# A change to a kernel

A Trainium2 kernel in Tile. Each change is traced through the code before it is run; then its result is given, and at the end why.

## The inputs

From the reference program:

~~~python
kernel_name = 'mk_adj_preln_d2_adj_512_122af1'
def setup_inputs(seed: int = 0):
    np.random.seed(seed)
    _w = jnp.asarray
    def _rec_inputs():
        import jax
        import jax.numpy as jnp
        _gk = jax.random.key(seed)
        x = -0.0002928 + 1 * jax.random.normal(jax.random.fold_in(_gk, 1), (3327, 512), jnp.float32)
        _a = jax.random.bernoulli(jax.random.fold_in(_gk, 2), 0.00480914, (3327, 3327))
        _a = jnp.logical_or(_a, jnp.swapaxes(_a, -1, -2))
        _a = jnp.logical_or(_a, jnp.eye(3327, dtype=bool))
        _af = _a.astype(jnp.float32)
        _af = _af * jax.random.uniform(jax.random.fold_in(_gk, 3), (3327, 3327), jnp.float32, 0.05, 5.41998)
        adj = _af
        return x, adj
    x, adj = _rec_inputs()
    def _L0_gnn_setup():
        import jax, jax.numpy as jnp
        import numpy as np
        N = 8192
        D = 512
        key = jax.random.key(seed)
        ks = jax.random.split(key, 6)
        s = 1.0 / np.sqrt(D)
        return {'x': jax.random.normal(ks[0], (N, D), jnp.float32), 'spatial_encoding': jax.random.normal(ks[1], (N, N), jnp.float32), 'edge_encoding': jax.random.normal(ks[2], (N, N), jnp.float32), 'Wq': jax.random.normal(ks[3], (D, D), jnp.float32) * s, 'bq': jnp.zeros((D,), jnp.float32), 'Wk': jax.random.normal(ks[4], (D, D), jnp.float32) * s, 'bk': jnp.zeros((D,), jnp.float32), 'Wv': jax.random.normal(ks[5], (D, D), jnp.float32) * s, 'bv': jnp.zeros((D,), jnp.float32)}
    _L0_gnn_all = _L0_gnn_setup()
    _L0_gnn_in = {k: v for k, v in _L0_gnn_all.items() if k in ('Wq', 'bq', 'Wk', 'bk', 'Wv', 'bv', )}
    del _L0_gnn_all
    def _L1_gnn_setup():
        import jax, jax.numpy as jnp
        import numpy as np
        N = 4096
        D_IN = 512
        D_OUT = 512
        key = jax.random.key(seed)
        k1, k2, k3 = jax.random.split(key, 3)
        X = jax.random.normal(k1, (N, D_IN), dtype=jnp.float32)
        A = jax.random.uniform(k2, (N, N), dtype=jnp.float32)
        W = jax.random.normal(k3, (D_OUT, D_IN), dtype=jnp.float32) * (1.0 / np.sqrt(D_IN))
        return {'X': X, 'A': A, 'W': W}
    _L1_gnn_all = _L1_gnn_setup()
    _L1_gnn_in = {k: v for k, v in _L1_gnn_all.items() if k in ('W', )}
    del _L1_gnn_all
    return {
        "x": x,
        "adj": adj,
        "L0_gnn_Wq": _L0_gnn_in["Wq"],
        "L0_gnn_bq": _L0_gnn_in["bq"],
        "L0_gnn_Wk": _L0_gnn_in["Wk"],
        "L0_gnn_bk": _L0_gnn_in["bk"],
        "L0_gnn_Wv": _L0_gnn_in["Wv"],
        "L0_gnn_bv": _L0_gnn_in["bv"],
        "L1_gnn_W": _L1_gnn_in["W"],
    }
~~~

## The kernel

This version passes the check below. Parts that the changes do not touch are left out, as marked.

~~~python
import itertools
import math
from contextlib import ExitStack, contextmanager
import concourse.bass as bass
import concourse.tile as tile
from concourse import mybir
from concourse.masks import make_identity
from concourse._compat import with_exitstack
F32 = mybir.dt.float32
AF = mybir.ActivationFunctionType
ALU = mybir.AluOpType
AX = mybir.AxisListType
P = 128
BW = 512
# ... lines 15 to 17 left out
ORDER = ("p5", "p1", "p6", "p7", "p2", "p3", "p4")
B_OF = {"p1": "B11", "p2": "B21", "p3": "B22", "p4": "T4", "p5": "T1", "p6": "T2", "p7": "T3"}
A_OF = {"p1": "A11", "p2": "A12", "p3": "S4", "p4": "A22", "p5": "S1", "p6": "S2", "p7": "S3"}
SUMS = ("S3", "S1", "S2", "S4")
HALF = 13
PAIRS = 6
STRIPS = (0, 14)
HT = (7, 6)
H = tuple(n * P for n in HT)
Q = tuple(n * P // 2 for n in HT)
# ... lines 28 to 41 left out
):
    nc = tc.nc
    N = out.shape[0]
    NP, D = x.shape
    DC = D // P
    NT = NP // P
    scale = 1.0 / math.sqrt(D)
    E = D // 2
# ... lines 50 to 56 left out
    banks = ctx.enter_context(tc.tile_pool(name="banks", bufs=1, space=bass.MemoryType.PSUM))
    def large(k, shape, name):
        return arena.tile(shape, F32, name=name, tag=f"large{k}")
    def mid(k, shape, name):
        return arena.tile(shape, F32, name=name, tag=f"mid{k}")
    def half(k, shape, name):
        return arena.tile(shape, F32, name=name, tag=f"half{k}")
    def bank(k, name):
        return banks.tile([P, BW], F32, name=name, tag=f"bank{k}")
    def ring(*slots):
        turn = itertools.cycle(slots)
        def take(shape, name):
            kind, k = next(turn)
            return kind(k, shape, name)
        return take
    @contextmanager
    def in_order(*engines):
        traced = nc.cur_bb.bb.instructions
        before = traced[-1]
        yield
        begin = next(k for k in reversed(range(len(traced))) if traced[k] is before) + 1
        last = {}
        for ins in traced[begin:]:
            if ins.engine in engines:
                if ins.engine in last:
                    tc.add_manual_dep(ins, last[ins.engine].name,
                                      mybir.DependencyInfo(mybir.DependencyClass.NoSync, mybir.DependencyReason.DATA),
                                      reason="in_order")
                last[ins.engine] = ins
    const = ctx.enter_context(tc.tile_pool(name="const", bufs=1))
    dram = ctx.enter_context(tc.tile_pool(name="dram", bufs=1, space=bass.MemoryType.DRAM))
    small = ctx.enter_context(tc.tile_pool(name="small", bufs=4))
    ident = const.tile([P, P], F32, name="ident")
    make_identity(nc, ident)
    mhalf = const.tile([P, 1], F32, name="mhalf")
    nc.vector.memset(mhalf, -0.5)
    ones = const.tile([P, 1], F32, name="ones")
    nc.vector.memset(ones, 1.0)
    pad = const.tile([P, 1], F32, name="pad")
    nc.vector.memset(pad, 0.0)
    if N < NP:
        nc.gpsimd.affine_select(pad, pad, pattern=[[0, 1]], compare_op=ALU.is_gt, fill=-1000.0,
                                base=N - (NT - 1) * P, channel_multiplier=-1)
    padding = const.tile([P, 1], F32, name="padding")
    nc.vector.tensor_scalar(padding, pad, -1e-3, None, op0=ALU.mult)
    bq_sb = const.tile([P, DC], F32, name="bq_sb")
    nc.sync.dma_start(bq_sb, bq)
    tot = const.tile([P, NT], F32, name="tot")
    E_AT = {"A12": 0, "A22": 1, "A11": 2, "S1": 3, "S3": 4, "S2": 5, "S4": 6}
    qd = dram.tile([P, DC, NP], F32, name="qd")
    pd = [[dram.tile([P, len(E_AT), H[s]], F32, name=f"p{s}_{t}") for t in range(HALF)] for s in range(2)]
    sumd = [[dram.tile([P, len(SUMS), H[s]], F32, name=f"sum{s}_{t}") for t in range(HALF)] for s in range(2)]
    totd = dram.tile([1, NP], F32, name="totd")
    x1d = [dram.tile([P, D], F32, name=f"x1d{i}") for i in range(NT)]
    rowd = [[dram.tile([P, D], F32, name=f"row{g}_{i}") for i in range(NT)] for g in range(3)]
    t2d = [[dram.tile([P, 4, P], F32, name=f"t2{g}_{t}") for t in range(PAIRS + 1)] for g in range(3)]
# ... lines 113 to 120 left out
        yield nc.vector.tensor_sub(b[7], b[2], b[5])
    def diagonal(a, r0, c0):
        lo, hi = max(r0, c0), min(r0 + P, c0 + a.shape[-1])
        return (slice(lo - c0, hi - c0), ident[:, lo - r0 : hi - r0]) if lo < hi else None
    def norm(src):
        st = small.tile([P, 6], F32, name="st")
        nc.vector.bn_stats(st, src)
        mv = small.tile([P, 2], F32, name="mv")
        nc.vector.bn_aggr(mv, st)
        ve = small.tile([P, 1], F32, name="ve")
# ... lines 131 to 139 stand in the diff
    B = {"m1": 0, "p2": 2, "p3": 3, "p5": 4, "p6": 5, "p7": 6, "p4": 7}
    hp = [large(k, [P, 7, 2, n * P], f"hp{k}") for k, (_, n) in enumerate(PACKS)]
    def h_of(t, product, c):
        k = next(k for k, (a, n) in enumerate(PACKS) if a <= t < a + n)
        o = (t - PACKS[k][0]) * P
        return hp[k][:, A[product], c, o : o + P]
    def psum_ring(*ks):
        turn = itertools.cycle(ks)
        return lambda name: bank(next(turn), name)
    x_bank, y_bank, z_bank, tp_bank = psum_ring(0, 1), psum_ring(2, 3), psum_ring(4, 5), psum_ring(6, 7)
    class Chain:
        before = None
        def __init__(self, product, first, more, last):
            X, Y, Z = x_bank("X"), y_bank("Y"), z_bank("Z")
            product(Y, "m1", True)
            first(0, Y, -1)
            product(Z, "p5", True)
            first(3, Z, -1)
            product(X, "p2", True)
            more(0, X)
            product(Y, "p6", False)
            first(1, Y, -1)
            Chain.finish()
            product(Z, "p3", False)
            more(1, Z)
            product(Y, "p7", False)
            more(3, Y)
            def rest():
                product(Y, "p4", False)
                first(2, Y, 1)
                last()
            Chain.before = rest
        @staticmethod
        def finish():
            if Chain.before:
                Chain.before()
            Chain.before = None
    x_ring = ring(*((mid, k) for k in range(10, 15)), (half, 13), (half, 14))
    n_ring = ring(*((mid, k) for k in range(4)))
    def load_x(i, queue=nc.sync):
        xt = x_ring([P, D], "xt")
        queue.dma_start(xt, x[i * P : (i + 1) * P])
        return xt
    order = [(k, t + y * HALF) for k in TURN for t in range(PACKS[k][0], sum(PACKS[k])) for y in range(2)]
    first = {i: load_x(i, nc.scalar) for _, i in order[:6]}
    def blocks(slots, name):
        return [b[:, k] for b in (half(j, [P, 2, 2, E], name) for j in slots) for k in range(2)]
    w_q, w_k = ([half(k, [P, 2, D], name) for k in slots] for name, slots in (("wq", (0, 1)), ("wk", (2, 3))))
# ... lines 188 to 191 left out
    u = const.tile([P, DC], F32, name="u")
    ps = [bank(k, "mm") for k in range(DC)]
# ... lines 194 to 197 left out
    for r in range(DC):
        for z in range(2):
            nc.scalar.mul(M[2 * (r // 2) + z][:, r % 2], ps[r][:, z * E : (z + 1) * E], scale)
    pu = bank(4, "pu")
    for r in range(DC):
        for c in range(DC):
            nc.tensor.matmul(pu[:, r : r + 1], w_k[c // 2][:, c % 2, r * P : (r + 1) * P], bq_sb[:, c : c + 1],
                             start=c == 0, stop=c == DC - 1)
    nc.vector.tensor_scalar(u, pu[:, :DC], scale, None, op0=ALU.mult)
    for _ in four_differences(M):
        pass
    nc.scalar.mul(M[0], M[0], -1.0)
    def h_transposed(k):
# ... lines 211 to 219 stand in the diff
                nc.tensor.transpose(pt[:, c], ht[:, c * P : (c + 1) * P], ident)
            w = slice((i % HALF - a) * P, (i % HALF - a + 1) * P)
            if i < HALF:
                nc.scalar.copy(hp[k][:, 0:2, :, w], pt.rearrange("p (a c) e -> p a c e", a=2))
            else:
                nc.scalar.copy(hp[k][:, 2, :, w], pt[:, 2:4])
                nc.vector.tensor_add(hp[k][:, 3, :, w], hp[k][:, 2, :, w], pt[:, 0:2])
                nc.vector.tensor_add(hp[k][:, 5, :, w], hp[k][:, 0, :, w], pt[:, 0:2])
        nc.vector.tensor_add(hp[k][:, 4], hp[k][:, 3], hp[k][:, 0])
        nc.vector.tensor_add(hp[k][:, 6], hp[k][:, 1], hp[k][:, 4])
    def project_q(k):
        a, n = PACKS[k]
        w = n * P
        qs = [half(8 + j, [P, 2, BW], "qs") for j in range(4)]
        def chain(o):
# ... lines 235 to 238 left out
            def first(j, ps, sign):
                d = 2 * (j % 2) + o
                nc.scalar.activation(qs[j][:, o, :w], ps[:, :w], AF.Identity, bias=u[:, d : d + 1], scale=float(sign))
            def more(j, ps):
                nc.vector.tensor_add(qs[j][:, o, :w], qs[j][:, o, :w], ps[:, :w])
            def last():
                if o == 1:
                    for j in range(4):
                        y, z = divmod(j, 2)
                        i = (y * HALF + a) * P
                        nc.gpsimd.dma_start(qd[:, 2 * z : 2 * z + 2, i : i + w], qs[j][:, :, :w])
            Chain(product, first, more, last)
# ... lines 251 to 253 left out
    for k, then in itertools.zip_longest(TURN, TURN[1:]):
        if then is not None:
# ... lines 256 to 258 left out
    g_rings = ring(*((mid, k) for k in range(4))), ring(*((mid, k) for k in range(4, 8)))
    o_ring = ring((mid, 8), (mid, 9))
    e_ring = ring((mid, 10), (mid, 11))
    acc_ring = ring((mid, 13), (mid, 14))
    q_slots = ((0, 14, 1, 2, 3, 4, 5, 6), (7, 14, 8, 9, 10, 11, 12, 13))
    def queries(n):
        s, q = groups[n]
        wd = Q[s]
# ... lines 267 to 272 left out
    def more_queries(n, qt):
        wd = Q[groups[n][0]]
        qt += [half(k, [P, 2, Q[0]], "qt")[:, :, :wd] for k in q_slots[n % 2][4:]]
        for _ in four_differences(qt):
# ... lines 277 to 279 left out
    def adjacency(s, q, t):
        wd, c = Q[s], q * Q[s]
        g = [take([P, 2, Q[0]], f"g{k}")[:, :, :wd] for k, take in enumerate(g_rings)]
        for k in range(2):
            r0, c0 = (k * HALF + t) * P, STRIPS[s] * P
# ... lines 285 to 287 left out
    class Pair:
        def __init__(self, n, t):
            self.n, self.t = n, t
            self.s, self.q = groups[n]
            self.wd, self.c = Q[self.s], self.q * Q[self.s]
            self.g = adjacency(self.s, self.q, t)
        def to(self, dst):
            return dst[self.s][self.t][:, :, self.c : self.c + self.wd]
        def sum_of_adjacency(self, m):
            g, t, s = self.g, self.t, self.s
            if m == 0:
                self.o = o_ring([P, 2, Q[0]], "o")[:, :, : self.wd]
# ... lines 300 to 302 left out
            for k, y in parts:
                d = diagonal(o, (k * HALF + t) * P, STRIPS[s] * P + y * H[s] + self.c)
                if d:
                    nc.vector.tensor_add(o[:, d[0]], o[:, d[0]], d[1])
            if m == 1:
                nc.gpsimd.dma_start(self.to(sumd)[:, 0:2], self.o)
        def multiply(self, qt):
            wd, g = self.wd, self.g
            a = [g[0][:, 0], g[0][:, 1], g[1][:, 0], g[1][:, 1]]
            def product(ps, name, start):
                for k in range(2):
                    nc.tensor.matmul(ps[:, :wd], h_of(self.t, name, k), qt[B[name]][:, k], start=start and k == 0,
                                     stop=k == 1, skip_group_check=True)
            def first(n, ps, sign):
                nc.vector.scalar_tensor_tensor(a[n], a[n], 2.0, ps[:, :wd], op0=ALU.mult,
                                               op1=ALU.add if sign > 0 else ALU.subtract)
                if n == 2:
                    nc.scalar.activation(g[1], g[1], AF.Exp, **({"bias": pad} if self.t == HALF - 1 else {}))
                    nc.gpsimd.dma_start(self.to(pd)[:, 0:2], g[1])
                beside[{0: 0, 3: 1, 1: 3, 2: 4}[n]]()
            def more(n, ps):
                nc.vector.tensor_add(a[n], a[n], ps[:, :wd])
                if n == 1:
                    nc.scalar.activation(g[0], g[0], AF.Exp)
                beside[{0: 2, 1: 5, 3: 6}[n]]()
            Chain(product, first, more, lambda: None)
        def s3(self):
            self.e = e_ring([P, 2, Q[0]], "e")[:, :, : self.wd]
            nc.vector.tensor_add(self.e[:, 0], self.g[0][:, 0], self.g[0][:, 1])
        def s1(self):
            s1 = self.g[0][:, 1]
            nc.vector.tensor_add(s1, s1, self.g[1][:, 1])
            nc.gpsimd.dma_start(self.to(pd)[:, 2:4], self.g[0])
        def s2(self):
# ... lines 337 to 345 stand in the diff
            if self.t == 0 and m == 0:
                Pair.acc = acc_ring([P, 2, Q[0]], "acc")[:, :, : self.wd]
            acc, new = Pair.acc, self.last if m else self.g[0][:, 1]
            if self.t == 0:
# ... lines 350 to 359 stand in the diff
                return
            lower, upper = acc[:1, 0], acc[:1, 1]
            nc.vector.tensor_copy(upper, Pair.second[:1, : self.wd])
            nc.vector.tensor_sub(lower, ps[:1, : self.wd], upper)
            c0 = STRIPS[self.s] * P
# ... lines 365 to 370 stand in the diff
            pairs[k] = Pair(*steps[k])
    def beside_of(k):
        def on(j, what, *args):
            if 0 <= j < len(steps):
                getattr(pairs[j], what)(*args)
        def difference():
            if k < len(steps) and steps[k][1] >= 6:
                next(more_of, None)
        return (
            lambda: (on(k - 2, "s4"), on(k - 2, "gather", 0)),
            lambda: (on(k - 1, "s3"), on(k - 2, "gather", 1)),
            lambda: on(k + 1, "sum_of_adjacency", 0),
            lambda: on(k + 1, "sum_of_adjacency", 1),
            lambda: (on(k - 2, "total", 0), difference()),
            lambda: (on(k - 2, "total", 1), on(k - 1, "s1")),
            lambda: on(k - 1, "s2"),
        )
    coming = queries(0)
    for _ in more_queries(0, coming):
# ... lines 390 to 392 left out
    for m in range(2):
        pairs[0].sum_of_adjacency(m)
    more_of = iter(())
    with in_order(*(e.engine for e in (nc.vector, nc.tensor, nc.gpsimd, nc.sync))):
        for k, (n, t) in enumerate(steps):
            if t == 0:
                qt = coming
            fetch(k + 2)
            if t == 2 and n + 1 < len(groups):
                coming = queries(n + 1)
                more_of = more_queries(n + 1, coming)
            beside = beside_of(k)
            pairs[k].multiply(qt)
        k = len(steps)
        beside = beside_of(k)
# ... lines 408 to 419 stand in the diff
            nc.vector.tensor_sub(other, tot[:, NT - 2 : NT - 1], tot[:, NT - 1 :])
            nc.vector.scalar_tensor_tensor(tot[:, NT - 1 :], other, padding, tot[:, NT - 1 :], op0=ALU.mult, op1=ALU.add)
        within = small.tile([P, NT], F32, name="within")
        nc.vector.tensor_scalar(within, tot, SMALL, None, op0=ALU.is_ge)
        good = small.tile([P, NT], F32, name="good")
        nc.vector.scalar_tensor_tensor(good, tot, LARGE, within, op0=ALU.is_le, op1=ALU.mult)
        most = small.tile([P, 2], F32, name="most")
        nc.vector.tensor_reduce(most[:, 0:1], tot, axis=AX.X, op=ALU.max)
        nc.vector.tensor_reduce(most[:, 1:2], tot, axis=AX.X, op=ALU.min)
        ps = bank(ROLE["p8"], "p8")
# ... lines 430 to 436 stand in the diff
        nc.vector.scalar_tensor_tensor(one[:, 3:4], one[:, 2:3], RATIO, one[:, 1:2], op0=ALU.mult, op1=ALU.is_ge)
        nc.vector.scalar_tensor_tensor(one[:, 3:4], one[:, 0:1], NT * P - 0.5, one[:, 3:4], op0=ALU.is_ge, op1=ALU.mult)
        nc.vector.tensor_scalar(bad, one[:, 3:4], 0.5, None, op0=ALU.is_lt)
    sd = const.tile([P, NT], F32, name="sd")
    rs = const.tile([P, NT], F32, name="rs")
    def weights(src):
        w = [half(k, [P, 2, D], "w") for k in (12, 13)]
# ... lines 444 to 458 stand in the diff
    def other_weights():
        wv_w1.append(weights(w1T))
    parts = {}
    def view(k, j):
        if k not in parts:
            n = PACKS[k][1]
            parts[k] = large(k, [P, n, 4, Q[0]], f"part{k}")
        return parts[k][:, j]
    def turns(*views):
        turn = itertools.cycle(views)
# ... lines 469 to 475 stand in the diff
        free = [view(k, j)[:, 2 * m : 2 * m + 2] for k, j in ((2, 2), (3, 0), (3, 1), (3, 2)) for m in range(2)]
        free = [f.rearrange("p a w -> p (a w)") for f in free] + [mid(k, [P, H[0]], f"ct{k}") for k in range(10)]
        for s in range(2):
# ... lines 479 to 485 stand in the diff
    out_ring = ring((half, 12), (half, 13), *spare[3:])
    xr_last = ring(*((half, k) for k in (4, 5, 6, 7)), (mid, 10), (mid, 11))
    out_last = ring((half, 12), (half, 13), *spare[2:], (half, 14))
    def left(g, s, what, t):
        js = [HALF - 1] if t is None else [t, t + PAIRS]
        a = a_ring().rearrange("p a w -> p (a w)")[:, : len(js) * H[s]].rearrange("p (k w) -> p k w", k=len(js))
        for k, j in enumerate(js):
            if g == 0:
                nc.sync.dma_start(a[:, k], pd[s][j][:, E_AT[what], :])
                continue
            if what in SUMS:
                nc.sync.dma_start(a[:, k], sumd[s][j][:, SUMS.index(what), :])
                continue
            y, z = int(what[1]) - 1, int(what[2]) - 1
            r0, c0 = (z * HALF + j) * P, STRIPS[s] * P + y * H[s]
            nc.sync.dma_start(a[:, k], adjT[r0 : r0 + P, c0 : c0 + H[s]])
            d = diagonal(a[:, k], r0, c0)
# ... lines 503 to 505 left out
    class Right:
        def __init__(self, g, r, t):
            self.g, self.r = g, r
            self.its = (HALF - 1,) if t is None else (t, t + PAIRS)
            self.n = len(self.its)
            self.t2 = t2d[g][PAIRS if t is None else t]
        def rows(self, dst, h, z):
            for k, i in enumerate(self.its):
                src = rowd[self.g][h * HALF + i]
                nc.sync.dma_start(dst[:, k], src if z is None else src[:, z * E : (z + 1) * E])
        def load(self):
            n, r = self.n, self.r
            self.b = b_ring([P, 8, P], "b")
            self.own = self.b[:, 0 : 2 * n].rearrange("p (k z) e -> p k (z e)", k=n)
            if r in ("p5", "p6"):
                self.two = r_ring([P, 2, D], "rows")[:, :n]
                self.rows(self.two, 0, None)
            if r in ("p7", "p4"):
                self.one = r_ring([P, 2, E], "rows")[:, :n]
                if r == "p7":
                    self.rows(self.one, 1, 1)
                else:
                    nc.sync.dma_start(self.one, self.t2[:, 0 : 2 * n].rearrange("p (k z) e -> p k (z e)", k=n))
            if r != "p5":
                self.rows(self.own, *{"p1": (0, 0), "p6": (1, 1), "p7": (0, 1), "p2": (1, 0), "p3": (1, 1), "p4": (1, 0)}[r])
        def make(self):
            own, r = self.own, self.r
# ... lines 533 to 543 left out
    class Step:
        def __init__(self, g, r, s, t, right):
            self.g, self.r, self.s, self.t, self.right = g, r, s, t, right
        def load(self):
            self.a = left(self.g, self.s, A_OF[self.r], self.t)
        def sums(self):
            if self.t is None:
                return
            self.o = o_ring3()[:, :, : Q[self.s]]
            four_sums(self.o, self.a.rearrange("p k y w -> p (k y) w"))
        def multiply(self, ps):
            a, b, w = self.a, self.right.b, Q[self.s]
            if self.t is None:
                for k, (y, z) in enumerate(((0, 0), (0, 1), (1, 0), (1, 1))):
                    nc.tensor.matmul(ps[("p2", "p3", "p4", "p8")[k]][:, :w], b[:, z], a[:, 0, y],
                                     start=k == 3, stop=True)
                return
            o = self.o
            for r, i, m in (
                ("p1", 0, a[:, 0, 0]), ("p6", 5, o[:, 2]), ("p7", 6, o[:, 0]), ("p5", 4, o[:, 1]),
                ("p2", 2, a[:, 1, 0]), ("p3", 3, o[:, 3]), ("p4", 7, a[:, 1, 1]),
            ):
                nc.tensor.matmul(ps[r][:, :w], b[:, i], m, start=self.t == 0,
                                 stop=self.t == PAIRS - 1 and r in ("p1", "p5", "p6", "p7"))
    def gather(ct, r, s, ps):
        hw, qw = H[s], Q[s]
        def region(y, z):
            return [ct[y][2 * z + k] for k in range(2)]
        place = {"p5": (1, 1), "p1": (0, 0)}.get(r)
        if place:
            to = region(*place)
        else:
            to = [cts["to"][k][:, :hw] for k in range(2)]
        p = {k: v[:, :qw] for k, v in ps.items()}
        lo, hi = slice(0, qw), slice(qw, hw)
        r11, r12, r21, r22 = region(0, 0), region(0, 1), region(1, 0), region(1, 1)
        def settle(w):
            for k in range(2):
                if r == "p6":
                    nc.vector.tensor_sub(r12[k][:, w], to[k][:, w], r11[k][:, w])
                elif r == "p7":
                    nc.vector.tensor_add(r21[k][:, w], to[k][:, w], r12[k][:, w])
                    nc.vector.tensor_sub(r12[k][:, w], r22[k][:, w], r12[k][:, w])
                    nc.vector.tensor_sub(r22[k][:, w], r21[k][:, w], r22[k][:, w])
                elif not place:
                    into = {"p2": r11, "p3": r12, "p4": r21}[r]
                    nc.vector.tensor_add(into[k][:, w], into[k][:, w], to[k][:, w])
        c11, c12, c21, c22 = to[0][:, lo], to[1][:, lo], to[0][:, hi], to[1][:, hi]
        nc.scalar.copy(c11, p["p1"])
        nc.vector.tensor_sub(c22, p["p6"], c11)
        nc.vector.tensor_add(c21, c22, p["p7"])
        nc.vector.tensor_sub(c12, c22, p["p5"])
        nc.vector.tensor_sub(c22, c21, p["p5"])
        nc.vector.tensor_add(c11, c11, p["p2"])
        nc.vector.tensor_sub(c12, p["p3"], c12)
        if r == "p4" and s == 1:
# ... lines 600 to 665 stand in the diff
        o = (out_ring if spot is None else out_last)([P, D], "r")
        nc.scalar.activation(o[:, c0:c1], pt[:, c0:c1], AF.Relu, scale=sd[:, i : i + 1])
        nc.vector.tensor_add(o[:, c0:c1], o[:, c0:c1], xr[:, c0:c1])
        store(out[i * P : i * P + n, c0:c1], o[:n, c0:c1], n)
    every = (*range(PAIRS), None)
    rights = {(g, r, t): Right(g, r, t) for g in range(3) for r in ORDER for t in every}
    steps = [Step(g, r, s, t, rights[g, r, t]) for g in range(3) for r in ORDER for s in range(2) for t in every]
    between = {}
    def number_of(g, r, s, t):
        return ((g * len(ORDER) + r) * 2 + s) * len(every) + t
    def at(k, what, *args):
        between.setdefault(k, []).append((what, args))
    early = []
    for g in range(3):
        for n, r in enumerate(ORDER):
# ... lines 681 to 737 stand in the diff
def general_kernel(
    ctx: ExitStack,
    tc: tile.TileContext,
    x: bass.AP,
    adj: bass.AP,
    adjT: bass.AP,
    wq: bass.AP,
    wk: bass.AP,
    wvT: bass.AP,
    bq: bass.AP,
    bv: bass.AP,
    w1T: bass.AP,
    out: bass.AP,
):
    nc = tc.nc
    N, D = x.shape
    DC = D // P
    NT = (N + P - 1) // P
    NB = (N + BW - 1) // BW
    TB = BW // P
    scale = 1.0 / math.sqrt(D)
    def rows(i):
        return min(P, N - i * P)
    def width(b):
        return min(BW, N - b * BW)
    def tiles_of(b):
        return range(b * TB, min(NT, (b + 1) * TB))
# ... lines 765 to 767 left out
    def load(dst, src, n):
        for a, z in pieces(n):
            nc.sync.dma_start(dst[a:z], src[a:z])
    def store(dst, src, n):
        for a, z in pieces(n):
            nc.gpsimd.dma_start(dst[a:z], src[a:z])
    const = ctx.enter_context(tc.tile_pool(name="const", bufs=1))
    held = ctx.enter_context(tc.tile_pool(name="held", bufs=1))
    work = ctx.enter_context(tc.tile_pool(name="work", bufs=2))
    psum = ctx.enter_context(tc.tile_pool(name="psum", bufs=2, space=bass.MemoryType.PSUM))
    dram = ctx.enter_context(tc.tile_pool(name="dram", bufs=1, space=bass.MemoryType.DRAM))
# ... lines 779 to 786 left out
    def h1(i):
        b, t = divmod(i, TB)
        return qh[b][: rows(i), :, t * P : (t + 1) * P]
    x1d = [dram.tile([rows(i), D], F32, name=f"x1d{i}") for i in range(NT)]
    def layernorm(dst, src, n):
        st = work.tile([P, 6], F32, name="st")
        nc.vector.bn_stats(st[:n], src)
        mv = work.tile([P, 2], F32, name="mv")
# ... lines 795 to 797 left out
        rstd = work.tile([P, 1], F32, name="rstd")
        nc.gpsimd.tensor_tensor(rstd[:n], ve[:n], mhalf[:n], op=ALU.pow)
        nc.vector.tensor_scalar(dst, src, mv[:n, 0:1], rstd[:n], op0=ALU.subtract, op1=ALU.mult)
    with tc.tile_pool(name="kv", bufs=1) as kv:
        hT = [kv.tile([P, DC, width(b)], F32, name=f"hT{b}") for b in range(NB)]
        v = [kv.tile([P, D], F32, name=f"v{i}") for i in range(NT)]
        with tc.tile_pool(name="proj", bufs=1) as proj:
            def load_x(i):
                xt = proj.tile([P, D], F32, name="xt", bufs=4)
# ... lines 807 to 815 left out
            bv_sb = proj.tile([P, D], F32, name="bv_sb")
# ... lines 817 to 832 left out
            def h_transposed(b):
                for i in tiles_of(b):
                    n, t = rows(i), i % TB
                    xt = first[i] if b == 0 else load_x(i)
# ... lines 837 to 841 left out
            def project(b):
                wd = width(b)
# ... lines 844 to 866 left out
        S = {}
        def scores(i):
# ... lines 869 to 872 left out
            for c in range(NB):
                wd = width(c)
# ... lines 875 to 877 left out
            xt = work.tile([P, D], F32, name="xr")
            load(xt[:n], x[i * P : i * P + n], n)
            for c in range(NB):
                wd = width(c)
# ... lines 882 to 889 left out
            sums = work.tile([P, NB], F32, name="sums")
            for c in range(NB):
                wd = width(c)
                nc.scalar.activation(ch[c][:n, :wd], ch[c][:n, :wd], AF.Exp, bias=nmx[:n],
                                     accum_out=sums[:n, c : c + 1])
            tot = work.tile([P, 1], F32, name="tot")
            nc.vector.reduce_sum(tot[:n], sums[:n], axis=AX.X)
            rs = work.tile([P, 1], F32, name="rs")
# ... lines 898 to 913 left out
        def attend(i):
            n = rows(i)
            _, xt, rs = S[i]
# ... lines 917 to 937 left out
    with tc.tile_pool(name="conv", bufs=1) as conv:
# ... lines 939 to 941 left out
        dg = [conv.tile([P, 1], F32, name=f"dg{i}") for i in range(NT)]
        sd = [conv.tile([P, 1], F32, name=f"sd{i}") for i in range(NT)]
        def chunk(j, b, diagonal):
            m, wd = rows(j), width(b)
# ... lines 946 to 957 left out
        def temp(b, axt):
# ... lines 959 to 965 left out
        waiting = None
        for b in range(NB):
            wd = width(b)
            acc = [psum.tile([P, BW], F32, name="mm", bufs=4) for _ in range(DC)]
            for j in range(NT):
# ... lines 971 to 975 left out
                if j == 1 and waiting:
                    temp(*waiting)
# ... lines 978 to 982 left out
        for b in range(NB):
            its = tiles_of(b)
            acc = [psum.tile([P, D], F32, name="mm", bufs=4) for _ in its]
            res = []
            for i in its:
                xr = conv.tile([P, D], F32, name="x1", bufs=8)
                load(xr, x1d[i], rows(i))
                res.append(xr)
            for j in range(NT):
# ... lines 992 to 997 left out
                if j == 1 and waiting:
                    temp(*waiting)
# ... lines 1000 to 1006 left out
def kernel(x, adj, L0_gnn_Wq, L0_gnn_bq, L0_gnn_Wk, L0_gnn_bk, L0_gnn_Wv, L0_gnn_bv, L1_gnn_W):
# ... lines 1008 to 1035 left out
    for name, a in ins.items():
        arrays[f"in_{name}_dram"] = a
        args.append(nc.dram_tensor(f"in_{name}_dram", a.shape, mybir.dt.from_np(a.dtype), kind="ExternalInput").ap())
    out = nc.dram_tensor("out_dram", x.shape, F32, kind="ExternalOutput").ap()
    with tile.TileContext(nc) as tc:
        with tc.tile_pool(name="flag", bufs=1) as flag:
# ... lines 1042 to 1048 left out
~~~

## The check

Each version is built for the chip and then run in the instruction-level simulator with its race detector on. The run must end, and the outputs must be finite and agree with the reference within bounds. A version can fail by a data race, a semaphore race, a deadlock, NaN or inf, wrong values, a read of memory that it has not written, or a refusal by the build. The simulator fills memory that was never written with NaN and refuses most reads of bytes that still belong to an earlier tile. Tile gives a tile its slot at its first write; tiles of one tag take their slots in the order in which the code first writes them, while other ready work may be reordered; a deadlock over slots is found when the kernel is built. The race detector takes semaphore waits and drains, with what follows from them, as order. Queue order serves between TensorE's matmuls and transposes, except in the row-tile case below; on another engine it does not order a compute instruction's write after an earlier compute instruction's read, whatever the distance. It also counts as data races, when nothing orders them, two engines on one PSUM bank and 32-partition quadrant, reads included; two matmuls from different row tiles of one tiling mode into one bank and quadrant; and two Pool instructions in which different Q7 cores both read or both write the same 16 partitions, the cores being counted from each operand's start partition. A wait on an engine's compute instruction covers its earlier compute instructions. Most reads of SBUF or PSUM bytes last written under another tensor's name are refused, padding included.

## Change 1, to the kernel above

~~~diff
--- before.py
+++ after.py
@@ -131,9 +131,11 @@
         nc.vector.tensor_scalar(ve, mv[:, 1:2], EPS, None, op0=ALU.add)
         rstd = small.tile([P, 1], F32, name="rstd")
         nc.gpsimd.tensor_tensor(rstd, ve, mhalf, op=ALU.pow)
-        nb = small.tile([P, 1], F32, name="nb")
-        nc.vector.scalar_tensor_tensor(nb, mv[:, 0:1], -1.0, rstd, op0=ALU.mult, op1=ALU.mult)
-        return rstd, nb
+        def bias():
+            nb = small.tile([P, 1], F32, name="nb")
+            nc.vector.scalar_tensor_tensor(nb, mv[:, 0:1], -1.0, rstd, op0=ALU.mult, op1=ALU.mult)
+            return nb
+        return rstd, bias
     PACKS = ((0, 4), (4, 3), (7, 3), (10, 3))
     TURN = (1, 2, 0, 3)
     A = {"m1": 0, "p2": 1, "p4": 2, "p5": 3, "p6": 4, "p7": 5, "p3": 6}
@@ -211,9 +213,9 @@
         a, n = PACKS[k]
         for _, i in (o for o in order if o[0] == k):
             xt = first.pop(i) if i in first else load_x(i)
-            rstd, nb = norm(xt)
+            rstd, bias = norm(xt)
             ht = n_ring([P, D], "ht")
-            nc.scalar.activation(ht, xt, AF.Relu, bias=nb, scale=rstd)
+            nc.scalar.activation(ht, xt, AF.Relu, bias=bias(), scale=rstd)
             nc.gpsimd.dma_start(rowd[0][i], ht)
             pt = tp_bank("tp").rearrange("p (c e) -> p c e", c=DC)
             for c in range(DC):
@@ -337,9 +339,7 @@
             nc.vector.tensor_add(self.e[:, 1], self.g[0][:, 0], self.g[0][:, 1])
             nc.gpsimd.dma_start(self.to(pd)[:, 4:6], self.e)
         def s4(self):
-            if self.t % 2 == 0:
-                Pair.fours = mid(12, [P, 2, Q[0]], "s4")
-            self.last = Pair.fours[:, self.t % 2, : self.wd]
+            self.last = fours[:, self.t % 2, : self.wd]
             nc.vector.tensor_add(self.last, self.e[:, 1], self.g[1][:, 0])
             nc.gpsimd.dma_start(self.to(pd)[:, 6], self.last)
         def gather(self, m):
@@ -350,10 +350,10 @@
                 nc.scalar.copy(acc[:, m], new)
             else:
                 nc.vector.tensor_add(acc[:, m], acc[:, m], new)
-        def total(self, m):
+        def total(self, m, own=None):
             if self.t < HALF - 1:
                 return
-            acc, ps = Pair.acc, tp_bank("tot")
+            acc, ps = Pair.acc, own or tp_bank("tot")
             nc.tensor.matmul(ps[:1, : self.wd], ones, acc[:, m], start=True, stop=True)
             if m == 0:
                 Pair.second = ps
@@ -365,6 +365,7 @@
             dst = totd[:, c0 : c0 + 2 * H[self.s]].rearrange("o (y w) -> o y w", y=2)
             nc.gpsimd.dma_start(dst[:, :, self.c : self.c + self.wd], acc[:1])
     pairs = {}
+    fours = mid(12, [P, 2, Q[0]], "s4")
     steps = [(n, t) for n in range(len(groups)) for t in range(HALF)]
     def fetch(k):
         if k < len(steps):
@@ -408,12 +409,17 @@
         for what in beside[:2]:
             what()
         Chain.finish()
-        for what in (*beside[5:], *beside_of(k + 1)):
+        for what in (*beside[5:], *beside_of(k + 1)[:2]):
             what()
-    nc.sync.dma_start(tot, totd[0].rearrange("(i p) -> p i", p=P))
+    def totals():
+        for m in range(2):
+            pairs[len(steps_of_scores) - 1].total(m, bank(ROLE["p8"], "tot"))
+        nc.sync.dma_start(tot, totd[0].rearrange("(i p) -> p i", p=P))
+    steps_of_scores = steps
     ROLE = {"p1": 0, "p6": 2, "p7": 4, "p5": 6, "p2": 7, "p3": 1, "p4": 5, "p8": 3}
     def seven():
         return {r: bank(ROLE[r], r) for r in ("p1", "p6", "p7", "p5", "p2", "p3", "p4")}
+    verdict = []
     def judge():
         if N < NP:
             other = small.tile([P, 1], F32, name="other")
@@ -430,7 +436,9 @@
         nc.tensor.matmul(ps[:1, :NT], ones, good, start=True, stop=True)
         for k in range(2):
             nc.tensor.transpose(ps[:1, (k + 1) * P : (k + 2) * P], most[:, k : k + 1], ident)
-        one = small.tile([1, 4], F32, name="one")
+        verdict.append(ps)
+    def judged():
+        ps, one = verdict[0], small.tile([1, 4], F32, name="one")
         nc.vector.reduce_sum(one[:, 0:1], ps[:1, :NT], axis=AX.X)
         nc.vector.tensor_reduce(one[:, 1:2], ps[:1, P : 2 * P], axis=AX.X, op=ALU.max)
         nc.vector.tensor_reduce(one[:, 2:3], ps[:1, 2 * P : 3 * P], axis=AX.X, op=ALU.min)
@@ -444,15 +452,19 @@
         for c in range(DC):
             nc.sync.dma_start(w[c // 2][:, c % 2], src[c * P : (c + 1) * P])
         return [w[c // 2][:, c % 2] for c in range(DC)]
+    mh = const.tile([P, NT], F32, name="mh")
+    nc.vector.memset(mh, -0.5)
+    dg = const.tile([P, NT], F32, name="dg")
+    bvs = []
     def prepare():
         wv_w1.append(weights(wvT))
-        nc.vector.reciprocal(rs, tot)
+        bvs.append(half(11, [P, D], "bv_sb"))
+        nc.sync.dma_start(bvs[0], bass.AP(tensor=bv.tensor, offset=bv.offset, ap=[[0, P], [1, D]]))
         LD = adjT.shape[1]
-        dg = const.tile([P, NT], F32, name="dg")
         with nc.allow_non_contiguous_dma(reason="the diagonal, once"):
             nc.sync.dma_start(dg, bass.AP(tensor=adjT.tensor, offset=adjT.offset, ap=[[LD + 1, P], [P * (LD + 1), NT]]))
-        mh = const.tile([P, NT], F32, name="mh")
-        nc.vector.memset(mh, -0.5)
+    def prepared():
+        nc.vector.reciprocal(rs, tot)
         nc.vector.tensor_scalar(dg, dg, 1.0, None, op0=ALU.add)
         nc.gpsimd.tensor_tensor(sd, dg, mh, op=ALU.pow)
     wv_w1 = []
@@ -469,7 +481,7 @@
         return lambda: view(*next(turn))
     a_ring = turns((0, 0), (0, 1), (0, 2), (0, 3), (1, 0))
     o_ring3 = turns((1, 1), (1, 2), (2, 0))
-    b_ring = ring(*((half, k) for k in (0, 1, 2, 3, 8, 9, 10, 11)))
+    b_ring = ring(*((half, k) for k in (0, 1, 2, 3, 8, 9, 10)))
     r_ring = ring(*((half, k) for k in (4, 5, 6, 7)))
     cts = {}
     def set_up():
@@ -479,7 +491,7 @@
             cts[s] = [[free.pop()[:, : H[s]] for d in range(DC)] for y in range(2)]
         cts["to"] = [free.pop() for k in range(2)]
     spare = [(mid, k) for k in range(10, 15)]
-    job_ring = ring(*spare[3:], (half, 14))
+    job_ring = ring(*spare[2:], (half, 14))
     h_ring = ring(*spare[:2])
     ts_ring = ring(*spare[:3])
     xr_ring = ring(*spare[:3], (half, 14))
@@ -600,66 +612,61 @@
             settle(lo)
         nc.vector.tensor_add(c21, c21, p["p4"])
         nc.vector.tensor_add(c22, c22, p["p8"])
-        if r == "p4" and s == 1:
-            settle(hi)
-        else:
-            settle(slice(0, hw))
+        return lambda: settle(hi if r == "p4" and s == 1 else slice(0, hw))
     def where(i):
         s = int(i >= STRIPS[1])
         return (s, *divmod(i - STRIPS[s], HT[s]))
     class Job:
-        def __init__(self, s, j):
-            self.s, self.j = s, j
+        def __init__(self, k, s, j):
+            self.k, self.s, self.j = k, s, j
         def load(self):
-            s, j, w, c0 = self.s, self.j, H[self.s], STRIPS[self.s] * P
-            self.s1, *self.a = (job_ring([P, H[0]], "job")[:, :w] for _ in range(3))
-            nc.sync.dma_start(self.s1, sumd[s][j][:, 1])
-            for k in range(2):
-                r0 = (k * HALF + j) * P
-                nc.sync.dma_start(self.a[k], adjT[r0 : r0 + P, c0 : c0 + w])
+            s, j, w = self.s, self.j, H[self.s]
+            self.a, self.b = (job_ring([P, H[0]], "job")[:, :w] for _ in range(2))
+            r0, c0 = (self.k * HALF + j) * P, STRIPS[s] * P
+            nc.sync.dma_start(self.a, sumd[s][j][:, 1 + self.k])
+            nc.sync.dma_start(self.b, adjT[r0 : r0 + P, c0 : c0 + w])
+            self.d = diagonal(self.b, r0, c0)
         def make(self):
-            before = self.s1
-            for k, a in enumerate(self.a):
-                nc.vector.tensor_add(a, a, before)
-                d = diagonal(a, (k * HALF + self.j) * P, STRIPS[self.s] * P)
-                if d:
-                    nc.vector.tensor_add(a[:, d[0]], a[:, d[0]], d[1])
-                nc.gpsimd.dma_start(sumd[self.s][self.j][:, 2 + k], a)
-                before = a
+            nc.vector.tensor_add(self.a, self.a, self.b)
+            if self.d:
+                nc.vector.tensor_add(self.a[:, self.d[0]], self.a[:, self.d[0]], self.d[1])
+            nc.gpsimd.dma_start(sumd[self.s][self.j][:, 2 + self.k], self.a)
     def times_weights(i, w):
         s, y, k = where(i)
         ps = bank(ROLE["p8"], "p8")
         for d in range(DC):
             nc.tensor.matmul(ps, cts[s][y][d][:, k * P : (k + 1) * P], w[d], start=d == 0, stop=d == DC - 1)
         return ps
-    attended = []
+    xts = {}
+    def attend_load(i):
+        xts[i] = view(2, 1).rearrange("p a w -> p (a w)")[:, len(xts) % 3 * D :][:, :D]
+        nc.scalar.dma_start(xts[i], x[i * P : (i + 1) * P])
     def attend(i):
-        if not attended:
-            bv_sb = mid(12, [P, D], "bv_sb")
-            nc.sync.dma_start(bv_sb, bass.AP(tensor=bv.tensor, offset=bv.offset, ap=[[0, P], [1, D]]))
-            attended.append(bv_sb)
-        xt = view(2, 1).rearrange("p a w -> p (a w)")[:, len(attended) % 3 * D :][:, :D]
-        attended.append(i)
-        nc.sync.dma_start(xt, x[i * P : (i + 1) * P])
-        ps = times_weights(i, wv_w1[0])
+        xt, ps = xts[i], times_weights(i, wv_w1[0])
         nc.vector.scalar_tensor_tensor(xt, ps, rs[:, i : i + 1], xt, op0=ALU.mult, op1=ALU.add)
-        nc.vector.tensor_add(xt, xt, attended[0])
+        nc.vector.tensor_add(xt, xt, bvs[0])
         nc.gpsimd.dma_start(x1d[i], xt)
-        rstd, nb = norm(xt)
+        normed[i] = norm(xt)
+    def attended(i):
         h1 = h_ring([P, D], "h1")
-        nc.scalar.activation(h1, xt, AF.Relu, bias=nb, scale=rstd)
+        nc.scalar.activation(h1, xts[i], AF.Relu, bias=normed[i][1](), scale=normed[i][0])
         nc.gpsimd.dma_start(rowd[1][i], h1)
+    normed = {}
     def temp(i):
         ps = times_weights(i, wv_w1[1])
         ts = ts_ring([P, D], "ts")
         nc.scalar.mul(ts, ps, sd[:, i : i + 1])
         nc.gpsimd.dma_start(rowd[2][i], ts)
+    xrs = {}
+    def finish_load(i, z=(0, 1), spot=None):
+        c0, c1 = z[0] * E, (z[-1] + 1) * E
+        xrs[i] = (xr_ring if spot is None else xr_last)([P, D], "xr")
+        nc.scalar.dma_start(xrs[i][:, c0:c1], x1d[i][:, c0:c1])
     def finish(i, z=(0, 1), spot=None):
         s, y, k = where(i)
         n = min(P, N - i * P)
         c0, c1 = z[0] * E, (z[-1] + 1) * E
-        xr = (xr_ring if spot is None else xr_last)([P, D], "xr")
-        nc.sync.dma_start(xr[:, c0:c1], x1d[i][:, c0:c1])
+        xr = xrs[i]
         pt = bank(ROLE["p8"] if spot is None else spot, "pt")
         for d in range(c0 // P, c1 // P):
             nc.tensor.transpose(pt[:, d * P : (d + 1) * P], cts[s][y][d][:, k * P : (k + 1) * P], ident)
@@ -681,57 +688,79 @@
             for t, e in enumerate(every):
                 k = number_of(g, n, 0, t)
                 rh = rights[g, r, e]
-                lead = 3 if n == 0 else 7
-                for what, when in ((rh.load, k - lead), (rh.make, k - 2 if n == 0 else k - 4)):
+                lead, make = (3, 2) if g and n == 0 else (5, 3)
+                for what, when in ((rh.load, k - lead), (rh.make, k - make)):
                     if when < 0:
                         early.append(what)
                     else:
                         at(when, what)
-    for g, what in ((0, attend), (1, temp), (2, finish)):
-        for t, i in {2: 0, 3: 1, 4: 2, 5: 3}.items():
-            at(number_of(g, 5, 1, t), what, i)
-        for t, i in enumerate((4, 5, 6, 14, 15, 16)):
-            at(number_of(g, 6, 0, t), what, i)
-        for t, its in {1: (7,), 2: (8, 9), 3: (10,), 4: (11, 12), 5: (13,)}.items():
-            for i in its:
-                at(number_of(g, 6, 1, t), what, i)
-        if g < 2:
-            for k, i in enumerate((*range(20, 26), *range(17, 20))):
-                at(number_of(g + 1, 0, 0, 0) + 2 * k, what, i)
-    for t, i in enumerate((17, 18, 19)):
-        at(number_of(2, 6, 1, t), finish, i)
-    for t, i in enumerate(range(20, NT)):
-        at(number_of(2, 4, 0, t), finish, i, (1,))
-    at(number_of(0, 0, 0, 1), prepare)
-    at(number_of(0, 0, 1, 1), judge)
-    at(number_of(1, 1, 0, 4), other_weights)
-    jobs = [Job(s, j) for s in range(2) for j in range(HALF)]
-    k0, k1 = number_of(0, 0, 0, 4), number_of(1, 1, 1, 2)
+    jobs = [Job(k, s, j) for k in range(2) for s in range(2) for j in range(HALF)]
+    k0, k1 = number_of(0, 0, 1, 0), number_of(1, 5, 0, 0) - 4
     for n, job in enumerate(jobs):
         k = k0 + n * (k1 - k0) // len(jobs)
         at(k, job.load)
         at(k + 2, job.make)
-    for k in range(2):
+    def rows(g, k, i, *z):
+        if g == 0:
+            at(k - 1, attend_load, i)
+            at(k, attend, i)
+            at(k + 1, attended, i)
+        elif g == 1:
+            at(k, temp, i)
+        else:
+            at(k - 1, finish_load, i, *z)
+            at(k, finish, i, *z)
+    for g in range(3):
+        for t, i in {2: 0, 3: 1, 4: 2, 5: 3}.items():
+            rows(g, number_of(g, 5, 1, t), i)
+        for t, i in enumerate((4, 5, 6, 14, 15, 16)):
+            rows(g, number_of(g, 6, 0, t), i)
+        for t, its in {1: (7,), 2: (8, 9), 3: (10,), 4: (11, 12), 5: (13,)}.items():
+            for i in its:
+                rows(g, number_of(g, 6, 1, t), i)
+        if g < 2:
+            for k, i in enumerate((*range(20, 26), *range(17, 20))):
+                rows(g, number_of(g + 1, 0, 0, 0) + 2 * k, i)
+    for t, i in enumerate((17, 18, 19)):
+        rows(2, number_of(2, 6, 1, t), i)
+    for t, i in enumerate(range(20, NT)):
+        rows(2, number_of(2, 4, 0, t), i, (1,))
+    for k, what in ((1, totals), (2, prepare), (6, prepared), (8, judge), (9, judged)):
+        at(k, what)
+    at(number_of(1, 1, 0, 4), other_weights)
+    for k in range(3):
         steps[k].load()
     for what in early:
         what()
-    steps[0].sums()
-    for k, step in enumerate(steps):
-        if k + 2 < len(steps):
-            steps[k + 2].load()
-        if k + 1 < len(steps):
-            steps[k + 1].sums()
+    for k in range(2):
+        steps[k].sums()
+    banks_of = {}
+    def run(k):
+        step = steps[k]
+        if k + 3 < len(steps):
+            steps[k + 3].load()
         if step.t == 0:
-            ps = seven()
+            banks_of.update(seven())
         if not cts:
             set_up()
         if step.t is None:
-            ps["p8"] = bank(ROLE["p8"], "p8")
-        step.multiply(ps)
-        if step.t is None:
-            gather(cts[step.s], step.r, step.s, ps)
+            banks_of["p8"] = bank(ROLE["p8"], "p8")
+        step.multiply(banks_of)
+        rest = gather(cts[step.s], step.r, step.s, banks_of) if step.t is None else None
+        if k + 2 < len(steps):
+            steps[k + 2].sums()
+        if rest:
+            rest()
         for what, args in between.get(k, ()):
             what(*args)
+    last = number_of(2, 6, 1, 0)
+    with in_order(*(e.engine for e in (nc.vector, nc.tensor, nc.gpsimd, nc.scalar, nc.sync))):
+        for k in range(last):
+            run(k)
+    for k in range(last, len(steps)):
+        run(k)
+    for i in range(20, NT):
+        finish_load(i, (0,), True)
     for n, i in enumerate(range(20, NT)):
         finish(i, (0,), (0, 2, 4, 6, 7, 1)[n])
 @with_exitstack
~~~

### Trace

1. The hunks in diff order.
 - `norm` returns a closure `bias` instead of tile `nb`; tags `st`, `mv`, `ve`, `rstd`, `nb` sit in pool `small`, bufs=4.
 - `h_transposed` calls `bias()` inside the activation.
 - `s4` uses one tile `fours` on `mid12`, in place of a new tile for each even t.
 - `total` takes `own`, a bank given by the caller.
 - The tail of the score loop runs `beside_of(k + 1)[:2]`; the last `total` moves to `totals`.
 - `judge` is split into `judge` and `judged`; `prepare` into `prepare` and `prepared`; `bv_sb` moves from `mid12` to `half11`; `b_ring` loses `half11`.
 - `job_ring` becomes `mid12`, `mid13`, `mid14`, `half14`.
 - `gather` returns a closure for `settle`.
 - `Job` handles one k; `attend` and `finish` get separate loads on the scalar queue.
 - The schedule is rebuilt, with loads 3 ahead, sums 2 ahead, and `in_order` over five engines up to `last`.

2. `norm` and `bias`. In `h_transposed` the closure runs in the next statement but one, so `nb` is written before the activation reads it. In `attend`, `normed[i] = norm(xt)` runs at k and `attended` at k+1. Between them up to two rows share a step: `its` (8, 9) at t=2 of (g=0, r6, s=1). `rstd` has four slots, and in `attend` and `attended` at most two or three are live. At most one extra `norm` per row lies between a `rstd` and its reader. That is within four.

3. Order inside one step's `between` list. For (8, 9) at k: `attend(8)`, `attend(9)`; `attended(7)` at k was appended when row 7 was registered, before `attend(8)`. `attend_load(10)` is appended at k after those. `xts` has three places in `view(2, 1)`, offset `len(xts) % 3 * D`. The `view(2,1)` shape is [P, 2·, Q0]: `[P, n, 4, Q[0]]` sliced `[:, j]` is 4·448 = 1792 columns; 3·512 = 1536 fits. At the evaluation of `xts[i] = ...`, the right side runs first, so `len(xts)` is the count before. Live rows: row 7 loaded at t=0, attended at t=2. Rows 8, 9 load at t=1; row 10 loads at t=2. Order at t=2: registration order is row 7's (load t0, attend t1, attended t2), row 8's (t1, t2, t3), row 9's, then row 10's load at t2. So `attended(7)` precedes `attend_load(10)`, which takes row 7's place. Rows 11, 12 load at t=3: the list there is `attended(8)`, `attended(9)`, `attend(10)`, then loads of 11 and 12, which take the places of 8 and 9. Row 13 loads at t=4, after `attended(10)`, on 10's place. Tile tracks the write after the reads of one tile, so order follows the code.

4. `view(2,1)` and other users. Free views are (2,2), (3,0), (3,1), (3,2); `o_ring3` uses (1,1), (1,2), (2,0); `a_ring` has (0,0) to (0,3) and (1,0). PACKS counts are 4, 3, 3, 3, so all indices exist. No overlap appears.

5. `a_ring` with loads 3 ahead: five places. At run(k), `steps[k+3].load()` writes place (k+3)%5; the holders k, k+1, k+2 stay intact. `gather` for g=0 does not read `a`. `o_ring3` has three places; sums at k+2 come after `multiply(k)` and write (k+2)%3 where steps with t None skip a take, so the count runs even slower. Holders k+1 and maybe k are untouched, or k is already read. The initial loop loads 0..2 and sums 0..1. This agrees.

6. `b_ring`, seven slots. Each right is loaded at k−5 or k−lead and used at k of s=0 and again at k+7 for s=1. Question: are seven slots enough? A right r has index number_of(g,n,0,t) and is last read at number_of(g,n,1,t) = +7. The seven rights of one r occupy all seven slots until the s=1 pass ends. The next r's right t is loaded at (+14+t)−5 = k+9+t in terms of base, while slot t is last read at base+7+t. The load thus comes in the list after run(base+9+t), so base+7+t has passed. `make` at +14+t−3 = base+11+t. With `lead` 3 it is later still. So the ring holds.
 The previous round: within group n=0 for g≥1, lead 3: load at base+14+t−3. Fine. Its `rowd` rows must be written first: rowd[1] rows 20..25, 17..19 are written at number_of(1,0,0,0)+2k, through +16, +1 for `attended`.

7. Does any read of `rowd[1]` come before its write? p5 reads `rows(self.two, 0, None)`: rows h=0, i in 0..12 only; `its` are t, t+6, or 12. Row 7, needed by t=1, is attended at number_of(0,6,1,1)+1; row 12 attends at (0,6,1,4), attended at t=5; row 13 attended at the None step. p5 t=0 loads at base−3, i.e. (0,6,1,4): needs rows 0 and 6. Row 6 is attended earlier. t=1 loads at (0,6,1,5): needs rows 1 and 7. t=2 loads at None step: rows 2, 8, row 8 attended at t=3. t=3, at base+0: rows 3, 9. t=4: rows 4, 10. t=5: 5, 11. None at base+3: row 12, attended at (0,6,1,5). All precede.
 p1 at n=1 loads `own` (0,0): half 0, fine. p6 reads rows h=1: 13 to 25; first load is base+28−5 = base+23. Rows 17..19 come at +12, +14, +16, attended +17. Good. For g=2 `temp` writes at +16. Good.

8. `t2d`, sums and jobs. For g=1 `left` reads `sumd[..][SUMS.index(what)]` for p5 S1 (1), p6 S2 (2), p7 S3 (0), p3 S4 (3). Jobs write index 2+k: k=0 writes S2, k=1 writes S4 from slot 1+k, which is S1 then S2. Job k=1 reads index 2, written by job k=0 for the same (s, j), 26 jobs earlier. k0 = number_of(0,0,1,0) = 7; k1 = number_of(1,5,0,0) − 4 = 98+70−4 = 164. 52 jobs in 157 steps, about 3 apart. S2 is read for p6 (n=2) at g=1: number 98+28 = 126, load at 123. The k=0 jobs end at n=25: 7+25·157//52 = 7+75 = 82, make at 84. S4 for p3 at n=5: 168; load in run(165). Last job n=51: 7+153 = 160, make at 162. p3's position: ORDER p5, p1, p6, p7, p2, p3, p4, so n=5. Good.

9. Job arithmetic: S2 = S1 + A11-side plus diagonal? The old code: a0 += s1, plus diagonal, stored at 2; then a1 += a0, plus diagonal, stored at 3. The new k=0: a = S1 + b, diagonal of r0=(0·13+j)·128. k=1: a = S2 + b(r0=(13+j)·128). Same values; `self.d` columns apply to both shapes.

10. `job_ring` slots: four places, two per job. A job loads at k and makes at k+2, spacing 3. Two jobs need four. `spare` users: `h_ring` mid10, mid11; `ts_ring` mid10 to mid12; `xr_ring` mid10–12 and half14; `out_ring` half12, half13, mid13, mid14; `out_last` half12, half13, mid12 to mid14 and half14. `temp` starts at g=1, (1,5,1,2) = 98+77+2 = 177, after 162. No live overlap: `mid12` is job's until 159. Before that `fours` on `mid12` is read last by the tail. Rows' `attend` on `h_ring` mid10, 11 for steps 79.. to 115 do not touch jobs. Under g=0, `half14` belongs to `qt` earlier; the first job comes at step 7.

11. `acc` lies on `mid13`/`mid14` through `acc_ring`. `totals` runs at k=1 and reads `Pair.acc`; the first job load is at run(7). `totals` at step 1 uses `bank(ROLE["p8"], "tot")`, bank 3, twice. First call m=0: `Pair.second = ps`, tile on bank 3 with its row sum. Second call m=1: a new tile, tag `bank3`, bufs=1, is written by the matmul, then `tensor_copy(upper, Pair.second[:1, ...])` reads the first tile. Question: does the one slot allow both tiles? `bank(k, name)` uses tag `bank{k}` in pool `banks` with bufs=1. The second tile's first write needs the first tile's release, which depends on all accessors, including the copy that follows the second matmul in the code. In the old path `tp_bank` alternates banks 6 and 7, so both were live.

12. The order of `total`'s lines needs checking. Printed: `nc.tensor.matmul(ps...)`, then `if m == 0: Pair.second = ps` and `return`, then `tensor_copy(upper, Pair.second...)` and `tensor_sub(lower, ps, upper)`. The matmul for m=1 therefore comes before the only read of the first tile. For this read to run, `upper` = acc[:1, 1] must also be read by the second matmul first, since that matmul takes `acc[:, 1]` whole. So the copy waits on the second matmul, and the second matmul waits for the release of bank 3, which waits on the copy. That is a cycle. But does the `bank` argument evaluate per m? `for m in range(2): ... total(m, bank(ROLE["p8"], "tot"))` gives two tiles, one tag. `own or tp_bank("tot")` uses `own` if it is truthy; a tile object without a length of zero is truthy, so the two tp banks are not taken.

13. Does the m=0 call reach the write? `self.t < HALF - 1` returns for t<12; `pairs[len-1]` has t=12, so both calls run. `beside_of(k + 1)[:2]` omits `total` for the last pair, so `totals` is its only caller. Lines 354 to 366 show the guard and both branches. Nothing else separates the two tiles.

14. Remaining places, briefly. `half11` for `bv_sb`: weights use half12, 13; `b_ring` no longer takes 11. `dg` and `mh` are written before `prepared`. `verdict` bank 3 is read by `judged` at 9, before the p8 of step 13 in a later list entry; step 6's p8 precedes `judge` at 8. These close.

15. The forecast rests on the bank-3 pair: two tiles of a one-buffer tag, the first still to be read when the second is first written, with the read itself behind the second matmul. It is met when slots are allotted, on every schedule, before any value is computed. A deadlock found at the build is expected.

Verdict before the run: it deadlocks (chance of passing: 4 in 100).

### Result

The version deadlocked.

~~~text
DeadlockException: Deadlock detected!
Tile tot_3726 (needed by I-3727, InstMatmult from kernel.py::357) is waiting for a slot of tag 'bank3' of pool 'banks' (bufs=1); all of that tag's slots are held by tot_3724.
If the tiles on a line above must be live at the same time, raise bufs= for their tag or give some of them another tag.
  line 1069, in kernel: with tile.TileContext(nc) as tc:
~~~

## Trying a fix

Steps 11 to 13 found it: tot_3726, needed by matmult I-3727, waits for the one slot of 'bank3', which tot_3724 keeps for the later tensor_copy. seven() occupies the other banks, so the first sum must leave bank 3 before the second matmul.

~~~diff
--- before.py
+++ after.py
@@ -356,9 +356,9 @@
             acc, ps = Pair.acc, own or tp_bank("tot")
             nc.tensor.matmul(ps[:1, : self.wd], ones, acc[:, m], start=True, stop=True)
+            lower, upper = acc[:1, 0], acc[:1, 1]
             if m == 0:
-                Pair.second = ps
+                nc.vector.tensor_copy(lower, ps[:1, : self.wd])
                 return
-            lower, upper = acc[:1, 0], acc[:1, 1]
-            nc.vector.tensor_copy(upper, Pair.second[:1, : self.wd])
+            nc.vector.tensor_copy(upper, lower)
             nc.vector.tensor_sub(lower, ps[:1, : self.wd], upper)
             c0 = STRIPS[self.s] * P
~~~

The copy into acc[:1, 0] follows the matmul that consumed acc[:, 0] and ends the first tile's use. The second matmul then gets bank 3 and reads acc[:, 1] intact; only afterwards is upper overwritten. The stored values stay total 0 and total 1 minus total 0. The recounted rings and row orders hold, but the deadlock stopped the build, so a later slot fault or a race in the rebuilt schedule remains possible. Chance of passing: 80 in 100.

The patched version passed the check.

The run confirms the build, the values and, for the simulator's orders, the rebuilt rings; nothing was run on a chip. The patch cures the fault and keeps the whole change. It gives up only one extra `tensor_copy` per group: each first sum now passes through `acc[:1, 0]`, in the score loop as well, where two `tp_bank` tiles had sufficed. No other printed place takes a second `bank3` tile before the first is read.

## Why change 1 failed

A tile of a tag with one buffer keeps its slot until all its accessors are done, so its last read must not wait on the next tile's first write. Here the pool `banks` has `bufs=1`, and the copy into `acc[:1, 1]` must follow the matmul that reads it. Before the change `tp_bank` alternated banks 6 and 7, so both sums had a slot.

On a chip. The build stops while the instructions are being ordered, so no program exists and nothing reaches a chip.

The trace in hindsight. The forecast was right. Step 12 decided it, after step 11 counted two tiles on `bank3`. Step 3 is wrong in a shape: it says "The `view(2,1)` shape is [P, 2·, Q0]", but slicing `[P, n, 4, Q[0]]` by `[:, j]` gives [P, 4, 448], that is 1792 columns, as the same step then counts. Step 6 is wrong where it says that the seven rights occupy all seven slots "until the s=1 pass ends": by its own counts slot t is last read at base+7+t and is loaded again from base+9+t, while that pass still runs. Its conclusion that the ring holds stands.

Step 12 took a tile to count as true in `own or tp_bank("tot")`; the tag `bank3` in the message settles it. The trace named no second fault, and the passing run of the patched version bears out its closing of the other rings.

To carry over. When a change puts tiles that had separate slots on one tag with too few buffers for all of them, as here from a two-bank ring to one bank with `bufs=1`, check that no remaining use of the tile that holds the slot waits, directly or through other work, on the next tile's first write.
